# A change to a kernel

A Trainium2 kernel in raw Bass. Each change is traced through the code before it is run; then its result is given, and at the end why.

## The inputs

From the reference program:

~~~python
kernel_name = 'mk_adj_resnorm_d4_adj_r2_8b119c'
~~~

The reference program's inputs, by name, type and shape:

~~~text
x: float32 [64, 128, 256]
adj: float32 [64, 128, 128]
L0_gnn_Wq_w: float32 [256, 256]
L0_gnn_Wq_b: float32 [256]
L0_gnn_Wk_w: float32 [256, 256]
L0_gnn_Wk_b: float32 [256]
L0_gnn_Wv_w: float32 [256, 256]
L0_gnn_Wv_b: float32 [256]
L1_gnn_W1: float32 [256, 256]
L1_gnn_b1: float32 [256]
L1_gnn_W2: float32 [256, 256]
L1_gnn_b2: float32 [256]
L1_gnn_W3: float32 [256, 256]
L1_gnn_b3: float32 [256]
L2_gnn_W1: float32 [512, 256]
L2_gnn_b1: float32 [512]
L2_gnn_gamma: float32 [512]
L2_gnn_beta: float32 [512]
L2_gnn_W2: float32 [256, 512]
L2_gnn_b2: float32 [256]
L3_gnn_Wq: float32 [256, 256]
L3_gnn_bq: float32 [256]
L3_gnn_Wk: float32 [256, 256]
L3_gnn_bk: float32 [256]
L3_gnn_Wv: float32 [256, 256]
L3_gnn_bv: float32 [256]
L3_gnn_Wo: float32 [256, 256]
L3_gnn_bo: float32 [256]
~~~

## The kernel

This version passes the check below. Parts that the changes do not touch are left out, as marked.

~~~python
from contextlib import ExitStack
import concourse.bass as bass
from concourse import mybir
F32 = mybir.dt.float32
F32R = mybir.dt.float32r
ALU = mybir.AluOpType
ACT = mybir.ActivationFunctionType
AX = mybir.AxisListType
P = 128
D = 256
C = D // P
GB = 4
N4 = GB * P
HID = 512
HC = HID // P
HEADS = 8
DH = D // HEADS
JR = P // DH
EPS = 1e-5
ATT = 2.0 * DH ** -0.5
WEIGHTS = [
    ("Wq0", C, D), ("Wk0", C, D), ("bq0", C, 1), ("bk0", C, 1), ("b1", C, 1), ("b2", C, 1), ("bup", HC, 1), ("gamma", HC, 1),
    ("beta", HC, 1), ("bqk3", 2 * C, 1), ("bv3", C, 1), ("Wv0T", C, D + 2), ("WdownT", HC, D + 1),
    ("W1", C, D), ("W2", C, D), ("W3", C, D), ("WupT", C, HID), ("Wqk3T", C, 2 * D), ("Wv3T", C, D), ("WoT", C, D),
]
PACKED = sum(c * n for _, c, n in WEIGHTS)
FIRST = sum(c * n for _, c, n in WEIGHTS[:13])
ROWS = ["bv0", "b3", "bdown", "bo3"]
SCHEDULE = [
    ("A", "att_t"), ("B", "gcn_3a0"), ("C", "mha_xt"), ("B", "gcn_3a1"), ("B", "x1_stats"), ("C", "x2_bias"),
    ("B", "x1_norm"), ("C", "mha_qk"), ("A", "incidence"), ("A", "att_v"), ("A", "att_scores"), ("C", "mha_scores0"),
    ("C", "mha_v0"), ("A", "att_turn"), ("A", "gram0"), ("C", "mha_max0"), ("C", "mha_exp0"), ("C", "mha_max1"),
    ("C", "mha_scores1"), ("C", "mha_v1"), ("C", "mha_exp1"), ("A", "gram1"), ("C", "mha_div0"), ("C", "mha_max2"),
    ("A", "att_out0"), ("B", "hyper_x"), ("A", "att_out1"), ("C", "mha_div1"), ("A", "x0_stats"), ("A", "x0_norm"),
    ("A", "gram_scale"), ("C", "mha_exp2"), ("B", "hyper_up"), ("B", "x1_twice"), ("C", "mha_turn0"), ("C", "mha_turn1"),
    ("A", "gcn_ax"), ("A", "x0_bias"), ("C", "mha_max3"), ("C", "mha_div2"), ("A", "gcn_1"), ("C", "mha_ctx0"),
    ("C", "mha_exp3"), ("A", "gcn_2s0"), ("C", "mha_wo0"), ("C", "mha_div3"), ("A", "gcn_2s1"), ("B", "squares"),
    ("C", "mha_turn2"), ("C", "mha_turn3"), ("C", "x3_norm0"), ("A", "gcn_2a"), ("C", "mha_ctx1"), ("B", "hyper_down0"),
    ("A", "x_split"), ("C", "mha_wo1"), ("B", "hyper_down1"), ("A", "x_rest"), ("A", "gcn_3s0"), ("B", "hyper_out"),
    ("B", "x2_stats"), ("B", "x2_norm"), ("C", "x3_norm1"), ("A", "gcn_3s1"), ("A", "gram_turn"),
]
PARTED = ["Wv0T", "W1", "WupT", "Wqk3T", "Wv3T"]
def build(nc, A):
    NG = A["x"].shape[0]
    ctx = ExitStack()
    with ctx:
        def sb(name, shape, dtype=F32):
            return ctx.enter_context(nc.sbuf_tensor(name, shape, dtype))
        def sem(name):
            return ctx.enter_context(nc.semaphore(name))
        ps = ctx.enter_context(nc.psum_tensor("ps", [P, 8, 512], F32))
        ps4 = ps[:].rearrange("p k (b n) -> p k b n", b=GB)
        ps2 = ps[:].rearrange("p k (b n) -> p k b n", b=2)
# ... lines 54 to 78 left out
        x2T = gxT = axT = sb("fT_high", [P, C, N4], F32R)
        fT_rest = sb("fT_rest", [P, C, N4], F32R)
        xT_high = sb("xT_high", [P, C, N4], F32R); xT_rest = sb("xT_rest", [P, C, N4], F32R)
        v0 = sb("v0", [P, GB, D + 1]); off0 = sb("off0", [P, GB]); raw0 = sb("raw0", [P, GB]); e0 = sb("e0", [P, GB, P]); p0 = sb("p0", [P, GB, P])
        p0T = sb("p0T", [P, N4]); rs0 = sb("rs0", [P, GB]); x0 = sb("x0", [P, GB, D])
        x1 = sb("x1", [P, GB, D])
        adjB = sb("adjB", [P, GB, P])
        hT = sb("hT", [P, GB, P]); cnt = sb("cnt", [P, 3, GB]); bhT = sb("bhT", [P, GB, P + 1])
# ... lines 87 to 110 left out
        rs0_ready = sem("rs0_ready"); off0_ready = sem("off0_ready"); xb_ready = sem("xb_ready"); res0_ready = sem("res0_ready")
# ... lines 112 to 130 left out
        block = ctx.enter_context(nc.Block())
        def run(eng, steps, last_in_loop=NG - 1):
            def turn(t):
                for stage, name in SCHEDULE:
                    back = "ABC".index(stage)
                    if name in steps and not (isinstance(t, int) and not 0 <= t - back < NG):
                        steps[name](t - back)
            for t in range(3):
                turn(t)
            with eng.Fori(3, last_in_loop + 1) as t:
                turn(t)
            for t in range(last_in_loop + 1, NG + 2):
                turn(t)
        def ahead(n, k, g):
            return n * (min(g + k, NG - 1) + 1) if isinstance(g, int) else n * (g + k + 1)
        def turn_bank(b):
            return 4 + 2 * (b % 2)
        def first(g):
            return isinstance(g, int) and g == 0
        def final(g):
            return isinstance(g, int) and g == NG - 1
        @block.sync
        def _(sp):
            sp.dma_start(packed[:, 0:FIRST], A["weights"][:, 0:FIRST]).then_inc(setup_in, 16)
            sp.dma_start(rows[:], A["rows"].partition_broadcast(P)).then_inc(setup_in, 16)
            sp.dma_start(xT[:], A["xT"][0]).then_inc(xT_in, 16)
            sp.dma_start(adjA[:], A["adj"][0]).then_inc(adjA_in, 16)
            sp.dma_start(x[:], A["x"][0]).then_inc(x_in, 16)
            sp.dma_start(adjTA[:], A["adjT"][0]).then_inc(adjTA_in, 16)
            sp.dma_start(packed[:, FIRST:PACKED], A["weights"][:, FIRST:PACKED]).then_inc(weights_in, 16)
            sp.dma_start(adjB[:], A["adj"][0]).then_inc(adjB_in, 16)
            def next_xT(g):
                if not final(g):
                    sp.wait_ge(s0_done, g + 1)
                    sp.dma_start(xT[:], A["xT"][g + 1]).then_inc(xT_in, 16)
            def next_adjA(g):
                if not final(g):
                    sp.wait_ge(p0_ready, GB * g + GB)
                    sp.dma_start(adjA[:], A["adj"][g + 1]).then_inc(adjA_in, 16)
            def next_x(g):
                if not final(g):
                    sp.wait_ge(res0_ready, GB * g + GB)
                    sp.dma_start(x[:], A["x"][g + 1]).then_inc(x_in, 16)
            def next_adjTA(g):
                if not final(g):
                    sp.wait_ge(gcn_done, 2 * g + 2)
                    sp.wait_ge(inc_ready, g + 1)
                    sp.dma_start(adjTA[:], A["adjT"][g + 1]).then_inc(adjTA_in, 16)
            def next_adjB(g):
                if not final(g):
                    sp.wait_ge(masked_ready, GB * g + GB)
                    sp.dma_start(adjB[:], A["adj"][g + 1]).then_inc(adjB_in, 16)
            def store(g):
                sp.wait_ge(x3_ready, GB * g + GB)
                sp.dma_start(A["out"][g], x3[:]).then_inc(out_stored, 16)
            run(sp, {"att_scores": next_xT, "att_turn": next_adjA, "att_out1": next_x, "gcn_3a1": next_adjTA,
                     "mha_scores1": next_adjB, "x3_norm1": store}, NG - 2)
            sp.wait_ge(out_stored, 16 * NG)
        @block.tensor
        def _(pe):
            def mm(out, lhsT, rhs, k=0, n=1):
                return pe.matmul(out, lhsT, rhs, start=(k == 0), stop=(k == n - 1))
            def high_passes(out, weight, cols, data, c):
                mm(out, high[weight][:, c, cols], data[:, c, :], 2 * c, 3 * C)
                mm(out, rest[weight][:, c, cols], data[:, c, :], 2 * c + 1, 3 * C)
            def rest_pass(out, weight, cols, data_rest, c):
                return mm(out, high[weight][:, c, cols], data_rest[:, c, :], 2 * C + c, 3 * C)
            def passes(out, weight, data, data_rest, b):
                n = slice(b * P, (b + 1) * P)
                for c in range(C):
                    mm(out, data[:, c, n], high[weight][:, c, :], 3 * c, 3 * C)
                    mm(out, data[:, c, n], rest[weight][:, c, :], 3 * c + 1, 3 * C)
                    last = mm(out, data_rest[:, c, n], high[weight][:, c, :], 3 * c + 2, 3 * C)
                return last
# ... lines 205 to 227 left out
            def att_t(g):
# ... lines 229 to 235 left out
                for m in range(C):
                    for c in range(C):
                        last = rest_pass(ps[:, 1 - m, :], "att", slice(m * P, (m + 1) * P), xT_rest, c)
                    last.then_inc(t_done, 1)
            def att_v(g):
                for b in range(GB):
                    if b < 2:
                        if not first(g):
                            pe.wait_ge(res1_ready, 2 * g)
                    else:
                        pe.wait_ge(v0_ready, GB * g + b - 1)
                    passes(ps[:, 2 + b % 2, 0:D + 2], "Wv0T", xT_high, xT_rest, b).then_inc(v0_done, 1)
            def att_scores(g):
                pe.wait_ge(t_ready, 2 * g + 2)
                for b in range(GB):
                    for c in range(C):
                        last = mm(ps4[:, 0, b], tT[:, c, b * P:(b + 1) * P], xT[:, c, b * P:(b + 1) * P], c, C)
                last.then_inc(s0_done, 1)
            def att_turn(g):
                for b in range(GB):
                    pe.wait_ge(p0_ready, GB * g + b + 1)
                    last = pe.transpose(ps4[:, 1, b], p0[:, b, :], ident[:])
                last.then_inc(p0T_done, 1)
            def att_out(g, pair):
                pe.wait_ge(p0T_ready, g + 1)
                for b in (2 * pair, 2 * pair + 1):
                    if pair == 0:
                        pe.wait_ge(v0_ready, GB * g + GB)
                        if not (isinstance(g, int) and g < 2):
                            pe.wait_ge(v3_ready, 2 * g - 3 + b)
                    else:
                        pe.wait_ge(res0_ready, GB * g + b - 1)
                    mm(ps[:, 2 + b % 2, 0:D + 1], p0T[:, b * P:(b + 1) * P], v0[:, b, 0:D + 1]).then_inc(att_done, 1)
            def gcn_ax(g):
                pe.wait_ge(adjTA_in, 16 * g + 16)
                for b in range(GB):
                    pe.wait_ge(x0_ready, GB * g + b + 1)
                    for c in range(C):
                        last = mm(ps4[:, 2 + c, b], x0[:, b, c * P:(c + 1) * P], adjTA[:, b, :])
                last.then_inc(ax_done, 1)
            def gcn_1(g):
                pe.wait_ge(ax_ready, 2 * g + 2)
                pe.wait_ge(gm_ready, 2 * g + 2)
                for m in range(C):
                    for c in range(C):
                        high_passes(ps[:, m, :], "W1", slice(m * P, (m + 1) * P), axT, c)
                pe.wait_ge(ax_rest, 2 * g + 2)
                for m in range(C):
                    for c in range(C):
                        last = rest_pass(ps[:, m, :], "W1", slice(m * P, (m + 1) * P), fT_rest, c)
                    last.then_inc(z1_done, 1)
            def gcn_2s(g, pair):
                pe.wait_ge(z1_ready, 2 * g + 2)
                for b in (2 * pair, 2 * pair + 1):
                    for c in range(C):
                        last = mm(ps2[:, 2 + b // 2, b % 2], z1T[:, c, b * P:(b + 1) * P], w_g2[:, c, :], c, C)
                    if b % 2:
                        last.then_inc(s2_done, 1)
            def gcn_2a(g):
                for b in range(GB):
                    pe.wait_ge(s2_ready, 2 * g + 1 + b // 2)
                    for m in range(C):
                        last = mm(ps4[:, m, b], s2[:, b, m * P:(m + 1) * P], adjTA[:, b, :])
                last.then_inc(z2_done, 1)
            def gcn_3s(g, pair):
                pe.wait_ge(z2_ready, 2 * g + 2)
                for b in (2 * pair, 2 * pair + 1):
                    for c in range(C):
                        last = mm(ps2[:, 2 + b // 2, b % 2], z2T[:, c, b * P:(b + 1) * P], w_g3[:, c, :], c, C)
                last.then_inc(s3_done, 1)
            def gcn_3a(g, pair):
                pe.wait_ge(s3_ready, 2 * g + 1 + pair)
                for b in (2 * pair, 2 * pair + 1):
                    last = mm(ps2[:, 2 + pair, b % 2], adjTA[:, b, :], s3[:, b, :])
                last.then_inc(gcn_done, 1)
            def gram(g, pair):
                if pair == 0:
                    pe.wait_ge(inc_ready, g + 1)
                else:
                    pe.wait_ge(p0T_ready, g + 1)
                for b in (2 * pair, 2 * pair + 1):
                    last = mm(ps[:, pair, (b % 2) * (P + 1):(b % 2 + 1) * (P + 1)], hT[:, b, :], bhT[:, b, :])
                last.then_inc(gram_done, 1)
            def gram_turn(g):
                for b in range(GB):
                    pe.wait_ge(gm_ready, 2 * g + 1 + b // 2)
                    last = pe.transpose(ps4[:, 0, b], gm[:, b, :], ident[:])
                last.then_inc(gmT_done, 1)
            def hyper_x(g):
                if not first(g):
                    pe.wait_ge(masked_ready, GB * g)
                for b in range(GB):
                    pe.wait_ge(x1_ready, GB * g + b + 1)
                    for c in range(C):
                        last = mm(ps4[:, 6 + c, b], x1[:, b, c * P:(c + 1) * P], gmT[:, b, :])
                last.then_inc(gx_done, 1)
            def hyper_up(g):
                for f in range(HC):
                    if f == 2:
                        pe.wait_ge(gx_rest, 2 * g + 2)
                    for c in range(C):
                        pe.wait_ge(gx_ready, 2 * g + c + 1)
                        high_passes(ps[:, 4 + f, :], "WupT", slice(f * P, (f + 1) * P), gxT, c)
                for f in range(HC):
                    for c in range(C):
                        last = rest_pass(ps[:, 4 + f, :], "WupT", slice(f * P, (f + 1) * P), fT_rest, c)
                    last.then_inc(up_done, 1)
            def hyper_down(g, half):
                pe.wait_ge(up_ready, 4 * g + 4)
                for b in (2 * half, 2 * half + 1):
                    if b == 3 and not first(g):
                        pe.wait_ge(res3_ready, 2 * g)
                    for f in range(HC):
                        mm(ps[:, 4 + b, 0:D + 1], upT[:, f, b * P:(b + 1) * P], w_down[:, f, :], f, HC)
                pe.wait_ge(sqs_ready, g + 1)
                for b in (2 * half, 2 * half + 1):
                    mm(ps[:, 4 + b, D + 1:D + 2], sqs[:, 0, b * P:(b + 1) * P], mean_mat[:, 0:1]).then_inc(down_done, 1)
            def hyper_out(g):
                for b in range(GB):
                    pe.wait_ge(y2_ready, GB * g + b + 1)
                    last = mm(ps2[:, 4 + b // 2, b % 2], gmT[:, b, :], y2[:, b, :])
                    if b % 2:
                        last.then_inc(hyper_done, 1)
            def mha_xt(g):
                for b in range(GB):
                    pe.wait_ge(x2_ready, GB * g + b + 1)
                    for c in range(C):
                        last = pe.transpose(ps4[:, 6 + c, b], x2[:, b, c * P:(c + 1) * P], ident[:])
                last.then_inc(x2T_done, 1)
            def mha_qk(g):
                for m in range(2 * C):
                    if m == 2:
# ... lines 368 to 370 left out
                        high_passes(ps[:, 4 + m, :], "Wqk3T", slice(m * P, (m + 1) * P), x2T, c)
                for m in range(2 * C):
                    for c in range(C):
                        last = rest_pass(ps[:, 4 + m, :], "Wqk3T", slice(m * P, (m + 1) * P), fT_rest, c)
                    last.then_inc(qk_done, 1)
            def mha_v(g, pair):
                if pair == 0:
                    pe.wait_ge(res1_ready, ahead(2, 1, g))
                    pe.wait_ge(v0_ready, ahead(GB, 2, g))
                for b in (2 * pair, 2 * pair + 1):
                    last = passes(ps2[:, 2 + pair, b % 2], "Wv3T", x2T, fT_rest, b)
                last.then_inc(v3_done, 1)
            def mha_scores(g, pair):
                if pair == 0:
                    pe.wait_ge(qk_ready, 4 * g + 4)
                else:
                    pe.wait_ge(masked_ready, GB * g + 2)
                for bb in range(2):
                    b = 2 * pair + bb
                    for i in range(C):
                        for j in range(JR):
                            rows = slice(j * DH, (j + 1) * DH)
                            last = mm(ps4[:, 4 + j, 2 * bb + i], qkT[rows, i, b * P:(b + 1) * P], qkT[rows, C + i, b * P:(b + 1) * P])
                last.then_inc(s3h_done, 1)
            def mha_turn(g, b):
                pe.wait_ge(pr_ready, GB * g + b + 1)
                if b < 2:
                    pe.wait_ge(up_ready, ahead(4, 1, g) - 2 + 2 * b)
                if b == 2:
                    pe.wait_ge(res3_ready, 2 * g + 1)
                for k in range(HEADS):
                    last = pe.transpose(ps4[:, turn_bank(b) + k // 4, k % 4], pr[:, b, k, :], ident[:])
                last.then_inc(prT_done, 1)
            def mha_ctx(g, pair):
                pe.wait_ge(v3_ready, 2 * g + pair + 1)
                pe.wait_ge(prT_act, GB * g + 2 * pair + 2)
                pe.wait_ge(prT_dve, GB * g + 2 * pair + 2)
# ... lines 408 to 415 left out
            def mha_wo(g, pair):
                pe.wait_ge(ctx_ready, 2 * g + pair + 1)
                for bb in range(2):
                    for i in range(C):
                        last = mm(ps2[:, 5 + 2 * pair, bb], ctxT[:, i, bb, :], w_o[:, i, :], i, C)
                last.then_inc(wo_done, 1)
            run(pe, {
                "att_t": att_t, "att_v": att_v, "att_scores": att_scores, "att_turn": att_turn, "att_out0": lambda g: att_out(g, 0), "att_out1": lambda g: att_out(g, 1),
                "gcn_ax": gcn_ax, "gram0": lambda g: gram(g, 0), "gram1": lambda g: gram(g, 1), "gcn_1": gcn_1, "gram_turn": gram_turn, "gcn_2a": gcn_2a,
                "gcn_2s0": lambda g: gcn_2s(g, 0), "gcn_2s1": lambda g: gcn_2s(g, 1),
                "gcn_3s0": lambda g: gcn_3s(g, 0), "gcn_3s1": lambda g: gcn_3s(g, 1),
                "gcn_3a0": lambda g: gcn_3a(g, 0), "gcn_3a1": lambda g: gcn_3a(g, 1), "hyper_x": hyper_x, "hyper_up": hyper_up,
                "hyper_down0": lambda g: hyper_down(g, 0), "hyper_down1": lambda g: hyper_down(g, 1),
                "hyper_out": hyper_out, "mha_xt": mha_xt, "mha_qk": mha_qk,
                "mha_v0": lambda g: mha_v(g, 0), "mha_v1": lambda g: mha_v(g, 1),
# ... lines 431 to 436 left out
        def _(act):
            def att_t(g):
                for m in range(C):
                    act.wait_ge(t_done, 2 * g + m + 1)
                    act.activation(tT[:, m, :], ps[:, 1 - m, :], ACT.Identity, bias=t0[:, m:m + 1]).then_inc(t_ready, 1)
            def att_v(g):
                for b in range(GB):
                    act.wait_ge(v0_done, GB * g + b + 1)
                    act.copy(raw0[:, b:b + 1], ps[:, 2 + b % 2, D:D + 1])
                    act.copy(v0[:, b, 0:D], ps[:, 2 + b % 2, 0:D]).then_inc(v0_ready, 1)
                act.wait_ge(v0_ready, GB * g + GB)
                act.activation(off0[:], raw0[:], ACT.Identity, bias=c0[:]).then_inc(off0_ready, 1)
            def att_scores(g):
                act.wait_ge(s0_done, g + 1)
                act.wait_ge(off0_ready, g + 1)
                for b in range(GB):
                    act.activation(e0[:, b, :], ps4[:, 0, b], ACT.Exp, bias=off0[:, b:b + 1]).then_inc(e0_ready, 1)
            def att_turn(g):
                act.wait_ge(p0T_done, g + 1)
                act.copy(p0T[:], ps[:, 1, :]).then_inc(p0T_ready, 1)
            def mha_v(g, k):
                act.wait_ge(v3_done, 2 * g + k + 1)
                act.copy(v3[:, 2 * k:2 * k + 2, :], ps2[:, 2 + k]).then_inc(v3_ready, 1)
            def gcn_ax(g):
                act.wait_ge(ax_done, g + 1)
                for c in range(C):
                    act.copy(axT[:, c, :], ps[:, 2 + c, :]).then_inc(ax_ready, 1)
            def gcn_1(g):
                for m in range(C):
                    act.wait_ge(z1_done, 2 * g + m + 1)
                    act.activation(z1T[:, m, :], ps[:, m, :], ACT.Relu, bias=b_g1[:, m, :]).then_inc(z1_ready, 1)
            def gcn_2s(g, k):
                act.wait_ge(s2_done, 2 * g + k + 1)
                act.copy(s2[:, 2 * k:2 * k + 2, :], ps2[:, 2 + k]).then_inc(s2_ready, 1)
            def gcn_2a(g):
                act.wait_ge(z2_done, g + 1)
                for m in range(C):
                    act.activation(z2T[:, m, :], ps[:, m, :], ACT.Relu, bias=b_g2[:, m, :]).then_inc(z2_ready, 1)
            def gcn_3s(g, k):
                act.wait_ge(s3_done, 2 * g + k + 1)
                act.copy(s3[:, 2 * k:2 * k + 2, :], ps2[:, 2 + k]).then_inc(s3_ready, 1)
            def x_high(g):
                act.wait_ge(xT_in, 16 * g + 16)
                act.copy(xT_high[:], xT[:]).then_inc(x_high_ready, 1)
            def x_split(g):
                if not final(g):
                    x_high(g + 1)
            def gram_turn(g):
                act.wait_ge(gmT_done, g + 1)
                if not first(g):
                    act.wait_ge(hyper_done, 2 * g)
                act.copy(gmT[:], ps4[:, 0]).then_inc(gmT_ready, 1)
            def hyper_x(g):
                act.wait_ge(gx_done, g + 1)
                for c in range(C):
                    act.copy(gxT[:, c, :], ps[:, 6 + c, :]).then_inc(gx_ready, 1)
            def hyper_up(g):
                for f in range(HC):
                    act.wait_ge(up_done, 4 * g + f + 1)
                    act.activation(upT[:, f, :], ps[:, 4 + f, :], ACT.Relu, bias=b_up[:, f, :]).then_inc(up_ready, 1)
            def squares(g):
                for f in range(HC):
                    act.wait_ge(up_ready, 4 * g + f + 1)
                    if not first(g):
                        act.wait_ge(sqs_ready, g)
                    act.activation(sq[:, f, :], upT[:, f, :], ACT.Square).then_inc(sq_ready, 1)
            def mha_xt(g):
                act.wait_ge(x2T_done, g + 1)
                for c in range(C):
                    act.copy(x2T[:, c, :], ps[:, 6 + c, :]).then_inc(x2T_ready, 1)
            def mha_qk(g):
                for m in range(2 * C):
                    act.wait_ge(qk_done, 4 * g + m + 1)
                    act.activation(qkT[:, m, :], ps[:, 4 + m, :], ACT.Identity, bias=b_qk[:, m, :]).then_inc(qk_ready, 1)
            def mha_exp(g, b):
                act.wait_ge(mx_ready, GB * g + b + 1)
                for k in range(HEADS):
                    act.activation(pr[:, b, k, :], pr[:, b, k, :], ACT.Exp, bias=mx[:, b, 1, k:k + 1], scale=ATT,
                                   accum_out=den[:, b, 0, k:k + 1]).then_inc(exp_ready, 1)
            def mha_turn(g, b):
                act.wait_ge(prT_done, GB * g + b + 1)
                act.copy(prT[:, b % 2, 0:4, :], ps4[:, turn_bank(b)]).then_inc(prT_act, 1)
            def mha_ctx(g, pair):
                act.wait_ge(ctx_done, 2 * g + pair + 1)
                act.copy(ctxT[:].rearrange("p i b n -> p (i b) n"), ps4[:, 4 + 2 * pair]).then_inc(ctx_ready, 1)
            x_high(0)
            act.wait_ge(weights_in, 16)
            act.wait_ge(setup_done, 1)
            for name in ["att"] + PARTED:
                last = act.copy(high[name][:], w[name][:])
            last.then_inc(parts_high, 1)
            run(act, {
                "att_t": att_t, "att_v": att_v, "att_scores": att_scores, "att_turn": att_turn, "gcn_ax": gcn_ax, "gcn_1": gcn_1,
                "mha_v0": lambda g: mha_v(g, 0), "mha_v1": lambda g: mha_v(g, 1),
                "gram_turn": gram_turn, "gcn_2a": gcn_2a, "x_split": x_split,
                "gcn_3s0": lambda g: gcn_3s(g, 0), "gcn_3s1": lambda g: gcn_3s(g, 1),
                "gcn_2s0": lambda g: gcn_2s(g, 0), "gcn_2s1": lambda g: gcn_2s(g, 1), "squares": squares,
                "hyper_x": hyper_x, "hyper_up": hyper_up, "mha_xt": mha_xt, "mha_qk": mha_qk,
                "mha_exp0": lambda g: mha_exp(g, 0), "mha_exp1": lambda g: mha_exp(g, 1),
# ... lines 536 to 540 left out
        def _(dve):
            dve.memset(ones[:], 1.0)
            dve.memset(mean_mat[:], 1.0 / HID)
            dve.memset(v0[:, :, D:D + 1], 1.0).then_inc(ones_ready, 1)
            dve.wait_ge(ones_ready, 1)
            dve.wait_ge(setup_in, 32)
# ... lines 547 to 574 left out
            def residue(g, bank, high_part, high_ready, ready):
                for c in range(C):
                    dve.wait_ge(high_ready, C * g + c + 1)
                    dve.tensor_tensor(fT_rest[:, c, :], ps[:, bank + c, :], high_part[:, c, :], ALU.subtract).then_inc(ready, 1)
            def stats(i, g, pairs, t):
                bs = slice(2 * pairs[0], 2 * pairs[-1] + 2)
                base = 5 * (2 * g + pairs[0])
                n = 2 * len(pairs)
                for b in range(bs.start, bs.stop):
                    dve.bn_stats(st[i][:, b, :], t[:, b, :]).then_inc(norm_step[i], 1)
                dve.wait_ge(norm_step[i], base + n)
                dve.memset(held[:], 0.0)
                for b in range(bs.start, bs.stop):
                    dve.bn_aggr(mv[i][:, b, :], st[i][:, b, :]).then_inc(norm_step[i], 1)
                dve.wait_ge(norm_step[i], base + 2 * n)
                dve.tensor_scalar(var[i][:, bs], mv[i][:, bs, 1], EPS, None, ALU.add).then_inc(norm_step[i], len(pairs))
            def scale(i, g, pairs, t, ready):
                dve.wait_ge(rstd_ready[i], 2 * g + pairs[-1] + 1)
                for b in range(2 * pairs[0], 2 * pairs[-1] + 2):
                    dve.tensor_scalar(t[:, b, :], t[:, b, :], mv[i][:, b, 0:1], rstd[i][:, b:b + 1], ALU.subtract,
                                      ALU.mult).then_inc(ready, 1)
            def x0_stats(g):
                dve.wait_ge(res0_ready, GB * g + GB)
                stats(0, g, (0, 1), x0)
            def x0_norm(g):
                scale(0, g, (0, 1), x0, x0_ready)
            def x1_stats(g):
                dve.wait_ge(res1_ready, 2 * g + 2)
                stats(1, g, (0, 1), x1)
            def x1_norm(g):
                scale(1, g, (0, 1), x1, x1_ready)
            def x2_stats(g):
                dve.wait_ge(res2_ready, 2 * g + 2)
                stats(2, g, (0, 1), x2)
            def x2_norm(g):
                scale(2, g, (0, 1), x2, x2_ready)
            def x3_norm(g, pair):
                dve.wait_ge(res3_ready, 2 * g + pair + 1)
                stats(3, g, (pair,), x3)
                scale(3, g, (pair,), x3, x3_ready)
            def att_scores(g):
                dve.wait_ge(adjA_in, 16 * g + 16)
                for b in range(GB):
                    dve.wait_ge(e0_ready, GB * g + b + 1)
                    dve.tensor_tensor(p0[:, b, :], e0[:, b, :], adjA[:, b, :], ALU.mult).then_inc(p0_ready, 1)
            def att_out(g, pair):
                dve.wait_ge(xb_ready, g + 1)
                for b in (2 * pair, 2 * pair + 1):
                    dve.wait_ge(att_done, GB * g + b + 1)
                    dve.reciprocal(rs0[:, b:b + 1], ps[:, 2 + b % 2, D:D + 1]).then_inc(rs0_ready, 1)
                    dve.wait_ge(rs0_ready, GB * g + b + 1)
                    dve.scalar_tensor_tensor(out=x0[:, b, :], in0=ps[:, 2 + b % 2, 0:D], scalar=rs0[:, b:b + 1], in1=x[:, b, :],
                                             op0=ALU.mult, op1=ALU.add).then_inc(res0_ready, 1)
            def gcn_3a(g, k):
                dve.wait_ge(gcn_done, 2 * g + k + 1)
                dve.wait_ge(x0b_ready, g + 1)
                dve.tensor_tensor(x1[:, 2 * k:2 * k + 2, :], ps2[:, 2 + k], x0[:, 2 * k:2 * k + 2, :], ALU.add).then_inc(res1_ready, 1)
            def mha_xt(g):
                residue(g, 6, x2T, x2T_ready, x2T_rest)
            def hyper_x(g):
                residue(g, 6, gxT, gx_ready, gx_rest)
            def gcn_ax(g):
                residue(g, 2, axT, ax_ready, ax_rest)
            def incidence(g):
                def step(k):
                    dve.wait_ge(inc_step, 4 * g + k)
                dve.wait_ge(adjTA_in, 16 * g + 16)
                dve.tensor_scalar(hT[:], adjTA[:], 0.0, None, ALU.not_equal).then_inc(inc_step, 1)
                dve.tensor_copy(bhT[:, :, P:P + 1], adjTA[:, :, 0:1])
                step(1)
                dve.tensor_reduce(cnt[:, 0, :], hT[:], AX.X, ALU.add).then_inc(inc_step, 1)
                step(2)
                dve.tensor_scalar(cnt[:, 1, :], cnt[:, 0, :], 1.0, None, ALU.max).then_inc(inc_step, 1)
                step(3)
                dve.reciprocal(cnt[:, 2, :], cnt[:, 1, :]).then_inc(inc_step, 1)
                step(4)
                dve.tensor_tensor(bhT[:, :, 0:P], hT[:], cnt[:, 2, :].unsqueeze(2).broadcast_to([P, GB, P]), ALU.mult).then_inc(inc_ready, 1)
            def gram_scale(g):
                def deg(k):
                    dve.wait_ge(degree_step, 6 * g + k)
                dve.wait_ge(gram_done, 2 * g + 2)
                d = [dn[:, i, :] for i in range(5)]
                for k in range(2):
                    dve.tensor_copy(dn[:, 0, 2 * k:2 * k + 2], ps[:, k, 0:2 * P + 2].rearrange("p (b n) -> p b n", b=2)[:, :, P]).then_inc(degree_step, 1)
                deg(2)
                dve.tensor_scalar(d[1], d[0], 0.0, None, ALU.is_gt).then_inc(degree_step, 1)
                deg(3)
                dve.tensor_scalar(d[2], d[1], 0.0, None, ALU.is_equal).then_inc(degree_step, 1)
                deg(4)
                dve.scalar_tensor_tensor(out=d[3], in0=d[0], scalar=0.0, in1=d[2], op0=ALU.max, op1=ALU.add).then_inc(degree_step, 1)
                deg(5)
                dve.reciprocal(d[4], d[3]).then_inc(degree_step, 1)
                deg(6)
                for k in range(2):
                    for b in (2 * k, 2 * k + 1):
                        last = dve.tensor_scalar(gm[:, b, :], ps[:, k, (b % 2) * (P + 1):(b % 2) * (P + 1) + P],
                                                 dn[:, 4, b:b + 1], dn[:, 1, b:b + 1], ALU.mult, ALU.mult)
                    last.then_inc(gm_ready, 1)
            def hyper_down(g, half):
                def step(k):
                    dve.wait_ge(var_step, 8 * g + 4 * half + k)
                bs = slice(2 * half, 2 * half + 2)
                dve.wait_ge(down_done, GB * g + 2 * half + 2)
                for b in (2 * half, 2 * half + 1):
                    last = dve.tensor_copy(mom[:, b, :], ps[:, 4 + b, D:D + 2])
                last.then_inc(var_step, 1)
                step(1)
                dve.tensor_tensor(hv[:, 0, bs], mom[:, bs, 0], mom[:, bs, 0], ALU.mult).then_inc(var_step, 1)
                step(2)
                dve.tensor_tensor(hv[:, 1, bs], mom[:, bs, 1], hv[:, 0, bs], ALU.subtract).then_inc(var_step, 1)
                step(3)
                dve.tensor_scalar(hv[:, 2, bs], hv[:, 1, bs], 0.0, EPS, ALU.max, ALU.add).then_inc(var_step, 1)
                dve.wait_ge(h_rstd_ready, 2 * g + half + 1)
                for b in (2 * half, 2 * half + 1):
                    dve.scalar_tensor_tensor(out=y2[:, b, :], in0=ps[:, 4 + b, 0:D], scalar=hv[:, 3, b:b + 1],
                                             in1=r_down[:], op0=ALU.mult, op1=ALU.add).then_inc(y2_ready, 1)
            def hyper_out(g):
                for k in range(2):
                    dve.wait_ge(hyper_done, 2 * g + k + 1)
                    dve.wait_ge(x1d_ready, g + 1)
                    dve.tensor_tensor(x2[:, 2 * k:2 * k + 2, :], ps2[:, 4 + k], x1[:, 2 * k:2 * k + 2, :], ALU.add).then_inc(res2_ready, 1)
            def mha_scores(g, pair):
                if pair == 0:
                    dve.wait_ge(adjB_in, 16 * g + 16)
                dve.wait_ge(s3h_done, 2 * g + pair + 1)
                for bb in range(2):
                    b = 2 * pair + bb
                    mask = adjB[:, b, :].unsqueeze(1).unsqueeze(1).broadcast_to([P, JR, C, P])
                    dve.tensor_tensor(pr[:, b].rearrange("p (j i) n -> p j i n", i=C), ps4[:, 4:8, 2 * bb:2 * bb + 2, :], mask,
                                      ALU.mult).then_inc(masked_ready, 1)
            def mha_max(g, b):
                dve.wait_ge(masked_ready, GB * g + b + 1)
                dve.tensor_reduce(mx[:, b, 0, :], pr[:, b], AX.X, ALU.max).then_inc(mx_step, 1)
                dve.wait_ge(mx_step, GB * g + b + 1)
                dve.tensor_scalar(mx[:, b, 1, :], mx[:, b, 0, :], -ATT, None, ALU.mult).then_inc(mx_ready, 1)
            def mha_div(g, b):
                dve.wait_ge(exp_ready, HEADS * (GB * g + b + 1))
                dve.reciprocal(den[:, b, 1, :], den[:, b, 0, :]).then_inc(den_step, 1)
            def mha_turn(g, b):
                dve.wait_ge(prT_done, GB * g + b + 1)
                dve.tensor_copy(prT[:, b % 2, 4:8, :], ps4[:, turn_bank(b) + 1]).then_inc(prT_dve, 1)
            def mha_wo(g, pair):
                dve.wait_ge(wo_done, 2 * g + pair + 1)
                if pair == 0 and not first(g):
                    dve.wait_ge(out_stored, 16 * g)
                dve.wait_ge(x2b_ready, g + 1)
                bs = slice(2 * pair, 2 * pair + 2)
                dve.tensor_tensor(x3[:, bs, :], ps2[:, 5 + 2 * pair], x2[:, bs, :], ALU.add).then_inc(res3_ready, 1)
            run(dve, {
                "att_scores": att_scores, "incidence": incidence, "gram_scale": gram_scale,
                "att_out0": lambda g: att_out(g, 0), "att_out1": lambda g: att_out(g, 1),
                "gcn_3a0": lambda g: gcn_3a(g, 0), "gcn_3a1": lambda g: gcn_3a(g, 1),
                "mha_xt": mha_xt, "hyper_x": hyper_x, "gcn_ax": gcn_ax, "hyper_down0": lambda g: hyper_down(g, 0), "hyper_down1": lambda g: hyper_down(g, 1),
                "hyper_out": hyper_out,
                "x0_stats": x0_stats, "x1_stats": x1_stats, "x2_stats": x2_stats,
                "x0_norm": x0_norm, "x1_norm": x1_norm, "x2_norm": x2_norm,
                "x3_norm0": lambda g: x3_norm(g, 0), "x3_norm1": lambda g: x3_norm(g, 1),
# ... lines 732 to 740 left out
        def _(pool):
# ... lines 742 to 747 left out
            def inv_sqrt(i, g, pairs):
                pool.wait_ge(norm_step[i], 5 * (2 * g + pairs[-1]) + 5)
                bs = slice(2 * pairs[0], 2 * pairs[-1] + 2)
                pool.tensor_tensor(rstd[i][:, bs], var[i][:, bs], neg_half[:, bs], ALU.pow).then_inc(rstd_ready[i], len(pairs))
            def att_t(g):
                pool.wait_ge(x_in, 16 * g + 16)
                pool.tensor_tensor(x[:], x[:], r_v0[:].unsqueeze(1).broadcast_to([P, GB, D]), ALU.add).then_inc(xb_ready, 1)
            def x0_stats(g):
                inv_sqrt(0, g, (0, 1))
            def x1_stats(g):
                inv_sqrt(1, g, (0, 1))
            def x2_stats(g):
                inv_sqrt(2, g, (0, 1))
            def x0_bias(g):
                pool.wait_ge(ax_done, g + 1)
                pool.tensor_tensor(x0[:], x0[:], r_g3[:].unsqueeze(1).broadcast_to([P, GB, D]), ALU.add).then_inc(x0b_ready, 1)
            def x1_twice(g):
                pool.wait_ge(gx_done, g + 1)
                pool.tensor_tensor(x1[:], x1[:], x1[:], ALU.add).then_inc(x1d_step, 1)
                pool.wait_ge(x1d_step, g + 1)
                pool.tensor_tensor(x1[:], x1[:], r_b2[:].unsqueeze(1).broadcast_to([P, GB, D]), ALU.add).then_inc(x1d_ready, 1)
            def squares(g):
                pool.wait_ge(sq_ready, 4 * g + 2)
                pool.tensor_tensor(sqs[:, 1, :], sq[:, 0, :], sq[:, 1, :], ALU.add).then_inc(sqs_step, 1)
                pool.wait_ge(sqs_step, 2 * g + 1)
                pool.wait_ge(sq_ready, 4 * g + 3)
                pool.tensor_tensor(sqs[:, 0, :], sqs[:, 1, :], sq[:, 2, :], ALU.add).then_inc(sqs_step, 1)
                pool.wait_ge(sqs_step, 2 * g + 2)
                pool.wait_ge(sq_ready, 4 * g + 4)
                pool.tensor_tensor(sqs[:, 0, :], sqs[:, 0, :], sq[:, 3, :], ALU.add).then_inc(sqs_ready, 1)
            def hyper_down(g, half):
                pool.wait_ge(var_step, 8 * g + 4 * half + 4)
                bs = slice(2 * half, 2 * half + 2)
                pool.tensor_tensor(hv[:, 3, bs], hv[:, 2, bs], neg_half[:, bs], ALU.pow).then_inc(h_rstd_ready, 1)
            def x3_norm(g, pair):
                inv_sqrt(3, g, (pair,))
            def x2_bias(g):
                pool.wait_ge(x2T_done, g + 1)
                pool.tensor_tensor(x2[:], x2[:], r_o[:].unsqueeze(1).broadcast_to([P, GB, D]), ALU.add).then_inc(x2b_ready, 1)
            def mha_div(g, b):
                pool.wait_ge(den_step, GB * g + b + 1)
                pool.tensor_tensor(pr[:, b], pr[:, b], den[:, b, 1, :].unsqueeze(2).broadcast_to([P, HEADS, P]),
                                   ALU.mult).then_inc(pr_ready, 1)
            def x_rest(g):
                pool.wait_ge(x_high_ready, g + 1)
                pool.tensor_tensor(xT_rest[:], xT[:], xT_high[:], ALU.subtract).then_inc(x_rest_ready, 1)
            def next_x_rest(g):
                if not final(g):
                    x_rest(g + 1)
            x_rest(0)
            pool.wait_ge(setup_done, 1)
            run(pool, {
                "x_rest": next_x_rest,
                "att_t": att_t, "x0_bias": x0_bias, "x2_bias": x2_bias, "x1_twice": x1_twice, "squares": squares,
                "x0_stats": x0_stats, "x1_stats": x1_stats, "x2_stats": x2_stats,
                "x3_norm0": lambda g: x3_norm(g, 0), "x3_norm1": lambda g: x3_norm(g, 1),
                "hyper_down0": lambda g: hyper_down(g, 0), "hyper_down1": lambda g: hyper_down(g, 1),
                "mha_div0": lambda g: mha_div(g, 0), "mha_div1": lambda g: mha_div(g, 1),
                "mha_div2": lambda g: mha_div(g, 2), "mha_div3": lambda g: mha_div(g, 3)}, NG - 2)
def kernel(**inputs):
    import numpy as np
    import concourse.bacc as bacc
# ... lines 810 to 813 left out
    def grouped(a):
        return np.ascontiguousarray(a.reshape(n, GB, *a.shape[1:]).transpose(0, 2, 1, 3))
    def filled(a, k):
        return np.concatenate([a, np.zeros((a.shape[0], k), a.dtype)], axis=1)
# ... lines 818 to 834 left out
    A = {k: nc.dram_tensor(f"in_{k}", a.shape, F32, kind="ExternalInput").ap() for k, a in arrays.items()}
    A["out"] = nc.dram_tensor("out_x", (n, P, GB, D), F32, kind="ExternalOutput").ap()
# ... lines 837 to 841 left out
~~~

## The check

Each version is built for the chip and then run in the instruction-level simulator with its race detector on. The run must end, and the outputs must be finite and agree with the reference within bounds. A version can fail by a data race, a semaphore race, a deadlock, NaN or inf, wrong values, a read of memory that it has not written, or a refusal by the build. The simulator fills memory that was never written with NaN and refuses most reads of bytes that still belong to an earlier tile. The race detector takes semaphore waits and drains, with what follows from them, as order. Queue order serves between TensorE's matmuls and transposes, except in the row-tile case below; on another engine it does not order a compute instruction's write after an earlier compute instruction's read, whatever the distance. It also counts as data races, when nothing orders them, two engines on one PSUM bank and 32-partition quadrant, reads included; two matmuls from different row tiles of one tiling mode into one bank and quadrant; and two Pool instructions in which different Q7 cores both read or both write the same 16 partitions, the cores being counted from each operand's start partition. A wait on an engine's compute instruction covers its earlier compute instructions. Most reads of SBUF or PSUM bytes last written under another tensor's name are refused, padding included.

## Change 1, to the kernel above

~~~diff
--- before.py
+++ after.py
@@ -27,17 +27,17 @@
 FIRST = sum(c * n for _, c, n in WEIGHTS[:13])
 ROWS = ["bv0", "b3", "bdown", "bo3"]
 SCHEDULE = [
-    ("A", "att_t"), ("B", "gcn_3a0"), ("C", "mha_xt"), ("B", "gcn_3a1"), ("B", "x1_stats"), ("C", "x2_bias"),
-    ("B", "x1_norm"), ("C", "mha_qk"), ("A", "incidence"), ("A", "att_v"), ("A", "att_scores"), ("C", "mha_scores0"),
-    ("C", "mha_v0"), ("A", "att_turn"), ("A", "gram0"), ("C", "mha_max0"), ("C", "mha_exp0"), ("C", "mha_max1"),
-    ("C", "mha_scores1"), ("C", "mha_v1"), ("C", "mha_exp1"), ("A", "gram1"), ("C", "mha_div0"), ("C", "mha_max2"),
-    ("A", "att_out0"), ("B", "hyper_x"), ("A", "att_out1"), ("C", "mha_div1"), ("A", "x0_stats"), ("A", "x0_norm"),
-    ("A", "gram_scale"), ("C", "mha_exp2"), ("B", "hyper_up"), ("B", "x1_twice"), ("C", "mha_turn0"), ("C", "mha_turn1"),
-    ("A", "gcn_ax"), ("A", "x0_bias"), ("C", "mha_max3"), ("C", "mha_div2"), ("A", "gcn_1"), ("C", "mha_ctx0"),
-    ("C", "mha_exp3"), ("A", "gcn_2s0"), ("C", "mha_wo0"), ("C", "mha_div3"), ("A", "gcn_2s1"), ("B", "squares"),
-    ("C", "mha_turn2"), ("C", "mha_turn3"), ("C", "x3_norm0"), ("A", "gcn_2a"), ("C", "mha_ctx1"), ("B", "hyper_down0"),
-    ("A", "x_split"), ("C", "mha_wo1"), ("B", "hyper_down1"), ("A", "x_rest"), ("A", "gcn_3s0"), ("B", "hyper_out"),
-    ("B", "x2_stats"), ("B", "x2_norm"), ("C", "x3_norm1"), ("A", "gcn_3s1"), ("A", "gram_turn"),
+    ("A", "att_t"), ("B", "gcn_3a0"), ("C", "mha_xt"), ("B", "gcn_3a1"), ("A", "att_scores"), ("A", "att_v"),
+    ("C", "x2_bias"), ("B", "x1_stats"), ("A", "att_exp"), ("B", "x1_norm"), ("A", "incidence"), ("C", "mha_qk"),
+    ("A", "att_turn"), ("C", "mha_scores0"), ("A", "att_out"), ("C", "mha_max0"), ("C", "mha_exp0"), ("C", "mha_scores1"),
+    ("C", "mha_v0"), ("C", "mha_v1"), ("A", "gram"), ("C", "mha_max1"), ("C", "mha_div0"), ("A", "x0_stats"),
+    ("B", "hyper_x"), ("C", "mha_exp1"), ("C", "mha_div1"), ("A", "x0_norm"), ("A", "gram_scale"), ("C", "mha_max2"),
+    ("B", "hyper_up"), ("B", "x1_twice"), ("A", "gcn_ax"), ("C", "mha_turn0"), ("C", "mha_turn1"), ("C", "mha_exp2"),
+    ("A", "x0_bias"), ("C", "mha_max3"), ("C", "mha_div2"), ("A", "gcn_1"), ("C", "mha_ctx0"), ("C", "mha_exp3"),
+    ("A", "gcn_2s0"), ("C", "mha_wo0"), ("C", "mha_div3"), ("A", "gcn_2s1"), ("B", "squares"), ("C", "mha_turn2"),
+    ("C", "mha_turn3"), ("C", "x3_stats0"), ("C", "x3_norm0"), ("A", "gcn_2a"), ("C", "mha_ctx1"), ("B", "hyper_down0"),
+    ("A", "x_split"), ("C", "mha_wo1"), ("B", "hyper_down1"), ("C", "x3_stats1"), ("A", "x_rest"), ("A", "gcn_3s0"),
+    ("B", "hyper_out"), ("B", "x2_stats"), ("C", "x3_norm1"), ("B", "x2_norm"), ("A", "gcn_3s1"), ("A", "gram_turn"),
 ]
 PARTED = ["Wv0T", "W1", "WupT", "Wqk3T", "Wv3T"]
 def build(nc, A):
@@ -183,7 +183,7 @@
             def store(g):
                 sp.wait_ge(x3_ready, GB * g + GB)
                 sp.dma_start(A["out"][g], x3[:]).then_inc(out_stored, 16)
-            run(sp, {"att_scores": next_xT, "att_turn": next_adjA, "att_out1": next_x, "gcn_3a1": next_adjTA,
+            run(sp, {"att_scores": next_xT, "att_turn": next_adjA, "att_out": next_x, "gcn_3a1": next_adjTA,
                      "mha_scores1": next_adjB, "x3_norm1": store}, NG - 2)
             sp.wait_ge(out_stored, 16 * NG)
         @block.tensor
@@ -256,28 +256,25 @@
                     pe.wait_ge(p0_ready, GB * g + b + 1)
                     last = pe.transpose(ps4[:, 1, b], p0[:, b, :], ident[:])
                 last.then_inc(p0T_done, 1)
-            def att_out(g, pair):
+            def att_out(g):
                 pe.wait_ge(p0T_ready, g + 1)
-                for b in (2 * pair, 2 * pair + 1):
-                    if pair == 0:
-                        pe.wait_ge(v0_ready, GB * g + GB)
-                        if not (isinstance(g, int) and g < 2):
-                            pe.wait_ge(v3_ready, 2 * g - 3 + b)
-                    else:
-                        pe.wait_ge(res0_ready, GB * g + b - 1)
-                    mm(ps[:, 2 + b % 2, 0:D + 1], p0T[:, b * P:(b + 1) * P], v0[:, b, 0:D + 1]).then_inc(att_done, 1)
+                pe.wait_ge(v0_ready, GB * g + GB)
+                for b in range(GB):
+                    mm(ps[:, (b + 2) % 4, 0:D + 1], p0T[:, b * P:(b + 1) * P], v0[:, b, 0:D + 1]).then_inc(att_done, 1)
             def gcn_ax(g):
                 pe.wait_ge(adjTA_in, 16 * g + 16)
+                if not (isinstance(g, int) and g < 2):
+                    pe.wait_ge(v3_ready, 2 * g - 2)
                 for b in range(GB):
                     pe.wait_ge(x0_ready, GB * g + b + 1)
                     for c in range(C):
                         last = mm(ps4[:, 2 + c, b], x0[:, b, c * P:(c + 1) * P], adjTA[:, b, :])
                 last.then_inc(ax_done, 1)
             def gcn_1(g):
-                pe.wait_ge(ax_ready, 2 * g + 2)
                 pe.wait_ge(gm_ready, 2 * g + 2)
                 for m in range(C):
                     for c in range(C):
+                        pe.wait_ge(ax_ready, 2 * g + c + 1)
                         high_passes(ps[:, m, :], "W1", slice(m * P, (m + 1) * P), axT, c)
                 pe.wait_ge(ax_rest, 2 * g + 2)
                 for m in range(C):
@@ -308,13 +305,11 @@
                 for b in (2 * pair, 2 * pair + 1):
                     last = mm(ps2[:, 2 + pair, b % 2], adjTA[:, b, :], s3[:, b, :])
                 last.then_inc(gcn_done, 1)
-            def gram(g, pair):
-                if pair == 0:
-                    pe.wait_ge(inc_ready, g + 1)
-                else:
-                    pe.wait_ge(p0T_ready, g + 1)
-                for b in (2 * pair, 2 * pair + 1):
-                    last = mm(ps[:, pair, (b % 2) * (P + 1):(b % 2 + 1) * (P + 1)], hT[:, b, :], bhT[:, b, :])
+            def gram(g):
+                pe.wait_ge(inc_ready, g + 1)
+                pe.wait_ge(res0_ready, GB * g + GB)
+                for b in range(GB):
+                    last = mm(ps[:, b // 2, (b % 2) * (P + 1):(b % 2 + 1) * (P + 1)], hT[:, b, :], bhT[:, b, :])
                 last.then_inc(gram_done, 1)
             def gram_turn(g):
                 for b in range(GB):
@@ -374,9 +369,8 @@
                         last = rest_pass(ps[:, 4 + m, :], "Wqk3T", slice(m * P, (m + 1) * P), fT_rest, c)
                     last.then_inc(qk_done, 1)
             def mha_v(g, pair):
-                if pair == 0:
-                    pe.wait_ge(res1_ready, ahead(2, 1, g))
-                    pe.wait_ge(v0_ready, ahead(GB, 2, g))
+                pe.wait_ge(res1_ready, ahead(2, 1, g) - 1 + pair)
+                pe.wait_ge(res0_ready, ahead(GB, 2, g) - 3 + pair)
                 for b in (2 * pair, 2 * pair + 1):
                     last = passes(ps2[:, 2 + pair, b % 2], "Wv3T", x2T, fT_rest, b)
                 last.then_inc(v3_done, 1)
@@ -384,8 +378,10 @@
                 if pair == 0:
                     pe.wait_ge(qk_ready, 4 * g + 4)
                 else:
-                    pe.wait_ge(masked_ready, GB * g + 2)
+                    pe.wait_ge(masked_ready, GB * g + 1)
                 for bb in range(2):
+                    if pair == 1 and bb == 1:
+                        pe.wait_ge(masked_ready, GB * g + 2)
                     b = 2 * pair + bb
                     for i in range(C):
                         for j in range(JR):
@@ -420,8 +416,8 @@
                         last = mm(ps2[:, 5 + 2 * pair, bb], ctxT[:, i, bb, :], w_o[:, i, :], i, C)
                 last.then_inc(wo_done, 1)
             run(pe, {
-                "att_t": att_t, "att_v": att_v, "att_scores": att_scores, "att_turn": att_turn, "att_out0": lambda g: att_out(g, 0), "att_out1": lambda g: att_out(g, 1),
-                "gcn_ax": gcn_ax, "gram0": lambda g: gram(g, 0), "gram1": lambda g: gram(g, 1), "gcn_1": gcn_1, "gram_turn": gram_turn, "gcn_2a": gcn_2a,
+                "att_t": att_t, "att_v": att_v, "att_scores": att_scores, "att_turn": att_turn, "att_out": att_out,
+                "gcn_ax": gcn_ax, "gram": gram, "gcn_1": gcn_1, "gram_turn": gram_turn, "gcn_2a": gcn_2a,
                 "gcn_2s0": lambda g: gcn_2s(g, 0), "gcn_2s1": lambda g: gcn_2s(g, 1),
                 "gcn_3s0": lambda g: gcn_3s(g, 0), "gcn_3s1": lambda g: gcn_3s(g, 1),
                 "gcn_3a0": lambda g: gcn_3a(g, 0), "gcn_3a1": lambda g: gcn_3a(g, 1), "hyper_x": hyper_x, "hyper_up": hyper_up,
@@ -446,7 +442,7 @@
                     act.copy(v0[:, b, 0:D], ps[:, 2 + b % 2, 0:D]).then_inc(v0_ready, 1)
                 act.wait_ge(v0_ready, GB * g + GB)
                 act.activation(off0[:], raw0[:], ACT.Identity, bias=c0[:]).then_inc(off0_ready, 1)
-            def att_scores(g):
+            def att_exp(g):
                 act.wait_ge(s0_done, g + 1)
                 act.wait_ge(off0_ready, g + 1)
                 for b in range(GB):
@@ -526,7 +522,7 @@
                 last = act.copy(high[name][:], w[name][:])
             last.then_inc(parts_high, 1)
             run(act, {
-                "att_t": att_t, "att_v": att_v, "att_scores": att_scores, "att_turn": att_turn, "gcn_ax": gcn_ax, "gcn_1": gcn_1,
+                "att_t": att_t, "att_v": att_v, "att_exp": att_exp, "att_turn": att_turn, "gcn_ax": gcn_ax, "gcn_1": gcn_1,
                 "mha_v0": lambda g: mha_v(g, 0), "mha_v1": lambda g: mha_v(g, 1),
                 "gram_turn": gram_turn, "gcn_2a": gcn_2a, "x_split": x_split,
                 "gcn_3s0": lambda g: gcn_3s(g, 0), "gcn_3s1": lambda g: gcn_3s(g, 1),
@@ -608,22 +604,23 @@
                 stats(2, g, (0, 1), x2)
             def x2_norm(g):
                 scale(2, g, (0, 1), x2, x2_ready)
-            def x3_norm(g, pair):
+            def x3_stats(g, pair):
                 dve.wait_ge(res3_ready, 2 * g + pair + 1)
                 stats(3, g, (pair,), x3)
+            def x3_norm(g, pair):
                 scale(3, g, (pair,), x3, x3_ready)
-            def att_scores(g):
+            def att_exp(g):
                 dve.wait_ge(adjA_in, 16 * g + 16)
                 for b in range(GB):
                     dve.wait_ge(e0_ready, GB * g + b + 1)
                     dve.tensor_tensor(p0[:, b, :], e0[:, b, :], adjA[:, b, :], ALU.mult).then_inc(p0_ready, 1)
-            def att_out(g, pair):
+            def att_out(g):
                 dve.wait_ge(xb_ready, g + 1)
-                for b in (2 * pair, 2 * pair + 1):
+                for b in range(GB):
                     dve.wait_ge(att_done, GB * g + b + 1)
-                    dve.reciprocal(rs0[:, b:b + 1], ps[:, 2 + b % 2, D:D + 1]).then_inc(rs0_ready, 1)
+                    dve.reciprocal(rs0[:, b:b + 1], ps[:, (b + 2) % 4, D:D + 1]).then_inc(rs0_ready, 1)
                     dve.wait_ge(rs0_ready, GB * g + b + 1)
-                    dve.scalar_tensor_tensor(out=x0[:, b, :], in0=ps[:, 2 + b % 2, 0:D], scalar=rs0[:, b:b + 1], in1=x[:, b, :],
+                    dve.scalar_tensor_tensor(out=x0[:, b, :], in0=ps[:, (b + 2) % 4, 0:D], scalar=rs0[:, b:b + 1], in1=x[:, b, :],
                                              op0=ALU.mult, op1=ALU.add).then_inc(res0_ready, 1)
             def gcn_3a(g, k):
                 dve.wait_ge(gcn_done, 2 * g + k + 1)
@@ -652,7 +649,7 @@
             def gram_scale(g):
                 def deg(k):
                     dve.wait_ge(degree_step, 6 * g + k)
-                dve.wait_ge(gram_done, 2 * g + 2)
+                dve.wait_ge(gram_done, g + 1)
                 d = [dn[:, i, :] for i in range(5)]
                 for k in range(2):
                     dve.tensor_copy(dn[:, 0, 2 * k:2 * k + 2], ps[:, k, 0:2 * P + 2].rearrange("p (b n) -> p b n", b=2)[:, :, P]).then_inc(degree_step, 1)
@@ -721,8 +718,8 @@
                 bs = slice(2 * pair, 2 * pair + 2)
                 dve.tensor_tensor(x3[:, bs, :], ps2[:, 5 + 2 * pair], x2[:, bs, :], ALU.add).then_inc(res3_ready, 1)
             run(dve, {
-                "att_scores": att_scores, "incidence": incidence, "gram_scale": gram_scale,
-                "att_out0": lambda g: att_out(g, 0), "att_out1": lambda g: att_out(g, 1),
+                "att_exp": att_exp, "incidence": incidence, "gram_scale": gram_scale,
+                "att_out": att_out, "x3_stats0": lambda g: x3_stats(g, 0), "x3_stats1": lambda g: x3_stats(g, 1),
                 "gcn_3a0": lambda g: gcn_3a(g, 0), "gcn_3a1": lambda g: gcn_3a(g, 1),
                 "mha_xt": mha_xt, "hyper_x": hyper_x, "gcn_ax": gcn_ax, "hyper_down0": lambda g: hyper_down(g, 0), "hyper_down1": lambda g: hyper_down(g, 1),
                 "hyper_out": hyper_out,
@@ -779,7 +776,7 @@
                 pool.wait_ge(var_step, 8 * g + 4 * half + 4)
                 bs = slice(2 * half, 2 * half + 2)
                 pool.tensor_tensor(hv[:, 3, bs], hv[:, 2, bs], neg_half[:, bs], ALU.pow).then_inc(h_rstd_ready, 1)
-            def x3_norm(g, pair):
+            def x3_stats(g, pair):
                 inv_sqrt(3, g, (pair,))
             def x2_bias(g):
                 pool.wait_ge(x2T_done, g + 1)
@@ -800,7 +797,7 @@
                 "x_rest": next_x_rest,
                 "att_t": att_t, "x0_bias": x0_bias, "x2_bias": x2_bias, "x1_twice": x1_twice, "squares": squares,
                 "x0_stats": x0_stats, "x1_stats": x1_stats, "x2_stats": x2_stats,
-                "x3_norm0": lambda g: x3_norm(g, 0), "x3_norm1": lambda g: x3_norm(g, 1),
+                "x3_stats0": lambda g: x3_stats(g, 0), "x3_stats1": lambda g: x3_stats(g, 1),
                 "hyper_down0": lambda g: hyper_down(g, 0), "hyper_down1": lambda g: hyper_down(g, 1),
                 "mha_div0": lambda g: mha_div(g, 0), "mha_div1": lambda g: mha_div(g, 1),
                 "mha_div2": lambda g: mha_div(g, 2), "mha_div3": lambda g: mha_div(g, 3)}, NG - 2)
~~~

### Trace

1. The diff, in order.
 - `SCHEDULE`: reordered. `att_scores` now precedes `att_v`; `att_exp`, a single `att_out`, a single `gram` and `x3_stats0/1` are new names; `mha_v0` and `mha_v1` move behind `att_out`.
 - SP: `next_x` hangs on `att_out`.
 - PE `att_out`: banks `(b + 2) % 4`, that is 2, 3, 0, 1; its `v3_ready` and `res0_ready` waits go.
 - PE `gcn_ax`: gains `v3_ready` 2g-2. `gcn_1`: `ax_ready` per c.
 - PE `gram`: one call, one `gram_done`, a `res0_ready` wait.
 - PE `mha_v`: per-pair `res1_ready`, `res0_ready`.
 - PE `mha_scores`: pair 1 waits `masked_ready` 4g+1, then 4g+2 before bb=1; banks 4 to 7.
 - ACT/DVE: `att_exp` renamed; DVE `att_out` banks; `gram_scale` waits g+1; `x3_stats` split from `x3_norm`; Pool `x3_stats`; tables.

2. Does the early `att_scores` overwrite bank 0 before ACT has taken it? `att_t` m=1 writes bank 0 and ACT copies it, then `t_ready` reaches 2g+2, which `att_scores` waits for. The exp reads bank 0 later, under `s0_done` and `off0_ready`. ACT runs `att_v` before `att_exp`, so `off0_ready` g+1 can be met. e0 is rewritten only after the former `att_turn` on ACT waited `p0T_done`, which follows `p0_ready` for all four blocks.

3. `att_out` banks. For g=0: b=0 in bank 2, b=1 in bank 3, b=2 in bank 0, b=3 in bank 1. Banks 2 and 3 were last read by ACT's v0 copies; `pe.wait_ge(v0_ready, GB * g + GB)` is the fourth copy. Bank 0 was read by the exps; the chain e0_ready, p0_ready, p0T_done, p0T_ready orders them. Bank 1 was read by the p0T copy that increments `p0T_ready`. The removed `v3_ready` wait guarded an `mha_v` of the same turn, which now comes later. DVE reads `(b + 2) % 4` as well, so both sides agree.

4. `mha_v` in turn 2: C g=0, A is 2, B is 1. Pair 0 waits `res1_ready` 2*2-1=3, the first `gcn_3a` of B 1, reading bank 2; pair 1 waits 4, bank 3. `res0_ready` is 12-3=9 for pair 0, which is b=0 of A 2 in bank 2, and 10 for pair 1, b=1 in bank 3. At the last turns `min` holds pair 0's targets to counts already reachable: 2*NG-1 and 4*NG-3. Each bank's reader is covered.

5. `gcn_ax` overwrites banks 2 and 3 after `mha_v` of C g-2. `v3_ready` for that item ends at 2(g-2)+2 = 2g-2, exactly the wait. For g=0 and 1 no C item has run, and `x0_ready` follows the `att_out` reads.

6. `gram`: banks 0 and 1 held `att_out` b=2 and b=3; `res0_ready` 4g+4 covers the DVE reads. `gram_done` gains one per g, and `gram_scale` waits g+1. The count agrees. A wait on it in the left-out part of `att_t` cannot be seen, so none is assumed. In `gcn_1`, c=0 needs `ax_ready` 2g+1 and c=1 needs 2g+2; banks 0 and 1 are free by `gm_ready` 2g+2.

7. `x3_stats` split. One pair raises `norm_step[3]` by 2+2+1=5; Pool waits 5*(2g+pair)+5. Pool sees `hyper_down1`, `x3_stats1`, `x2_stats` in DVE's order, so no cycle arises there. `x2_stats` now lies between `x3_stats1` and `x3_norm1` but uses index 2 of the lists. The `held` memsets are separated by waits on later DVE increments. `store` waits `x3_ready` 4g+4, after `x3_norm1`.

8. Queue cycles elsewhere. ACT runs `mha_exp0` before `mha_v0`; exp0 needs DVE `mha_max0`, after DVE `att_out`, which needs PE `att_out`, which needs ACT `att_turn`, already earlier. PE `mha_scores1` needs DVE `mha_scores0`, which precedes DVE `att_out`. No cycle shows. `fT_high` is rewritten by `gxT` only after `gx_done`, behind `mha_v` on PE.

9. `mha_scores`, by banks. The output is `ps4[:, 4 + j, 2 * bb + i]`: for pair 0, b=0 fills column blocks 0 and 1 and b=1 fills 2 and 3, of every bank 4 to 7. DVE, after `s3h_done` 2g+1, runs two instructions reading `ps4[:, 4:8, 2 * bb:2 * bb + 2, :]`: b=0 raises `masked_ready` to 4g+1, b=1 to 4g+2. Both span all four banks and 128 partitions.
 Pair 1 on PE now begins at `pe.wait_ge(masked_ready, GB * g + 1)`. In turn 2, g=0, the value 1 says only that the b=0 read is finished. PE then writes b=2 into blocks 0 and 1 of banks 4 to 7. The bytes are disjoint from DVE's blocks 2 and 3, but the banks and quadrants are the same.

10. Is the b=1 read ordered ahead by another route? Between `mha_scores0` and `mha_scores1` PE runs only `att_out`, with waits `p0T_ready` and `v0_ready`. Both go back to ACT work, and `p0T_ready` also to DVE's `att_exp`, which lies before DVE's `mha_scores0`. No `res0_ready` wait stands there; `mha_v` and `gram`, which have one, come after. The wait for 4g+2 stands at `bb == 1`, after the eight b=2 matmuls. So nothing orders those writes with DVE's b=1 read, and DVE issues that read straight after b=0, when PE is released.

11. Does disjointness of columns excuse it? The Trainium skill's PSUM page says two engines on one bank and 32-partition quadrant collide at disjoint columns too, and asks for guarding by bank and quadrant. The previous wait of 4g+2 gave that guard; the new one does not.

12. Weighing: turns 0 and 1 run no C item, and their changed banks close by steps 2, 3, 5 and 6. The first fault expected is in turn 2, PE matmuls of `mha_scores1` b=2 against the DVE masked multiply of b=1 in banks 4 to 7. It is missing order on every schedule, recurring for each g. The values might well be right, yet the forecast is a PSUM bank race report.

Verdict before the run: it fails with a data race (chance of passing: 4 in 100).

### Result

The version failed with a data race.

~~~text
PsumBankConflict: PSUM bank conflict (core 0): PE WRITE(ps) and the earlier DVE READ(ps) both use PSUM bank 4, partitions 0-31, and nothing orders them: the earlier instruction is DVE instruction #201 and engine PE is only synchronized with DVE instructions through #200.
Prior Instruction I-3017 : DVE TensorTensor out=[dt.float32@pr_set+1024:[[4096, 128], [1, 1024]]] in=[dt.float32@ps_set+2304:[[4096, 128], [512, 4], [1, 256]], dt.float32@adjB_set+128:[[512, 128], [0, 4], [0, 2], [1, 128]]] op=AluOpType.mult  update:S[masked_ready]++1
Current Instruction I-693 :  PE Matmult wait:S[masked_ready]>=1 out=[dt.float32@ps_set+2048:[[4096, 128], [1, 128]]] in=[dt.float32@qkT_set+1280:[[2048, 32], [1, 128]], dt.float32@qkT_set+256:[[2048, 32], [1, 128]]] start_tensor_calc=True stop_tensor_calc=True tile_size=(32, 128) tile_position=(0, 0) 
~~~

## Trying a fix

Steps 9 and 10 found this fault: DVE instruction #201, the b=1 masked multiply, reads bank 4, while PE's Matmult waits only for `masked_ready` >= 1 and is synchronized through #200. The repair must put the count 4g+2 before the first pair-1 write; the `bb == 1` wait then becomes redundant.

~~~diff
--- before.py
+++ after.py
@@ -379,8 +379,6 @@
                     pe.wait_ge(qk_ready, 4 * g + 4)
                 else:
-                    pe.wait_ge(masked_ready, GB * g + 1)
+                    pe.wait_ge(masked_ready, GB * g + 2)
                 for bb in range(2):
-                    if pair == 1 and bb == 1:
-                        pe.wait_ge(masked_ready, GB * g + 2)
                     b = 2 * pair + bb
                     for i in range(C):
~~~

Both DVE reads of pair 0 now precede every pair-1 write in banks 4 to 7. DVE reaches `masked_ready` 4g+2 in `mha_scores0`, before its `att_out`, so no queue cycle arises. The other split waits in `mha_v` and `gcn_1` each match a whole bank or a separate operand. The risk left is a second fault from turn 2 onward in the reordered schedule, or in a left-out wait of `att_t`; passing is the likelier outcome. Chance of passing: 83 in 100.

The patched version passed the check.

The run confirms that one wait for `masked_ready` 4g+2 ahead of all pair-1 matmuls is enough for the check; the patched version was not run on a chip. The patch cures the fault. It gives up only the overlap of the b=2 matmuls with DVE's b=1 read and keeps the rest of the change. The other split waits passed with it, though no run tested any of them alone.

## Why change 1 failed

The deciding rule is one engine at a time per PSUM bank and 32-partition quadrant, even at disjoint columns; it comes from the check and from the Trainium skill's PSUM page. Before the change, the wait for 4g+2 ahead of the whole of pair 1 protected these lines. By that page a chip would be harmed when the accesses overlap in time: `PSUM_COLLISION`, and colliding reads return wrong data.

The trace in hindsight. Step 9 decided it, with step 10 ruling out another ordering route and step 11 supplying the bank rule. Step 6 noted the left-out part of `att_t` and rested nothing on it. The failing run did not itself settle the rearranged `att_out` banks and the changed `mha_v` waits of steps 3 to 5. The patched version keeps them, together with the `gcn_ax` wait, the single `gram` and the `x3_stats` split of steps 5 to 7, and its pass agrees with those steps without testing any of them alone.

To carry over. When a wait before PSUM writes is lowered to match only the columns being overwritten, list every bank and quadrant the writes touch and check that the wait, or another order, covers every earlier access by another engine, read or write, to any column there.
